# A change to a kernel

A Trainium2 kernel in raw Bass. Each change is traced through the code before it is run; then its result is given, and at the end why.

## The kernel

This version passes the check below. Parts that the changes do not touch are left out, as marked.

~~~python
from contextlib import ExitStack
import math
import numpy as np
import concourse.bass as bass
from concourse import mybir
F32, F32R = mybir.dt.float32, mybir.dt.float32r
I32, U32 = mybir.dt.int32, mybir.dt.uint32
ALU, ACT, AX = mybir.AluOpType, mybir.ActivationFunctionType, mybir.AxisListType
P = 128
HD = 64
HALF = 512
TOPK = 8
W = 32
G = P // W
REGION = 4096
# ... lines 16 to 23 left out
    def sb(self, name, shape, dt=F32):
        return self.stack.enter_context(self.nc.sbuf_tensor(f"{self.name}_{name}", shape, dt))
    def ps(self, name, shape, dt=F32):
        return self.stack.enter_context(self.nc.psum_tensor(f"{self.name}_ps_{name}", shape, dt))
    def sem(self, name):
        self.sems.append(self.nc.alloc_semaphore(f"{self.name}_{name}"))
        return self.sems[-1]
# ... lines 31 to 41 left out
def projections_pass(nc, ctxT, x, wkT, wvT, wqT, bk, bv, bq, xnst, kst, vst, qst):
    H, T = ctxT.shape
    C = H // P
    NB = T // HALF
    NH = H // HD
    ROUNDS, BANKS, PIECES, LN = C, 4, 4, HALF // P
# ... lines 48 to 52 left out
    with ExitStack() as st:
# ... lines 54 to 65 left out
        acc = s.ps("acc", [P, BANKS, HALF])
# ... lines 67 to 76 left out
        dve_passed, sp_passed = s.sem("dve_passed"), s.sem("sp_passed")
# ... lines 78 to 88 left out
        def is_first(t2, b):
# ... lines 90 to 124 left out
        with nc.Block() as block:
# ... lines 126 to 145 left out
                def body(p, t2, b):
                    after = following(p, t2, b)
                    if after is None:
                        return
                    if p == V and is_last(t2, b):
                        for j in range(2):
                            pool.wait_ge(xn_stored[j], 16 * LN * NB // 2)
                    load(*after)
                    if p < Q and is_first(t2, b):
                        for k in range(PIECES):
                            load_weights(pool, p + 1, 0, k)
                    if p < Q and is_last(t2, b):
                        for k in range(PIECES):
                            load_weights(pool, p + 1, 1, k)
                blocks(pool, body)
            @block.sync
            def _(sp):
# ... lines 163 to 168 left out
                def store(p, t2, b, g):
# ... lines 170 to 178 left out
                    for hh in range(2):
                        bh = t2 * NH + 2 * g + hh
                        for k, tile in enumerate((o_hi, o_lo)):
                            if p == K:
                                dst = kst[bass.ds(bh, 1), k * HD:(k + 1) * HD, cols]
                            else:
                                dst = qst[bass.ds(bh, 1), k, :, cols]
                            sp.dma_start(dst.rearrange("o d t -> (o d) t"), f32(tile[hh * HD:(hh + 1) * HD, q])).then_inc(stored[q], 16)
                def body(p, t2, b):
                    for g in range(ROUNDS):
                        store(p, t2, b, g)
                        if p == K and g % 2 == 0:
                            j, jb = norm_tile(t2, b, g), g // 2 % 2
                            sp.wait_ge(xn_done, j + 1)
                            sp.sem_inc(sp_passed, 1)
                            sp.dma_start(xnst[bass.ds(j * P, P), :], xn[:, jb]).then_inc(xn_stored[jb], 16)
                            if not (is_last(t2, b) and g // 2 + 2 >= LN):
                                load_x(j + 2, jb)
# ... lines 197 to 234 left out
                def body(p, t2, b):
                    after = following(p, t2, b)
                    if is_first(t2, b):
                        weights_high(p, 1, 0)
                        weights_high(p, 1, 1)
                    for g in range(ROUNDS):
                        evacuate(p, t2, b, g)
                        if is_first(t2, b) and g < 2:
                            weights_high(p, 1, 2 + g)
                        if after and g < PIECES:
                            high(*after, g)
                        if is_last(t2, b) and after and g in (3, 4):
                            weights_high(p + 1, 0, 2 * (g - 3))
                            weights_high(p + 1, 0, 2 * (g - 3) + 1)
                        if p == K and g % 2 == 0:
                            root(norm_tile(t2, b, g), g // 2 % 2)
# ... lines 251 to 300 left out
                def body(p, t2, b):
                    after = following(p, t2, b)
                    if is_first(t2, b):
                        weights_low(p, 1, 0)
                        weights_low(p, 1, 1)
                    for g in range(ROUNDS):
                        if after and after[0] == Q and g < PIECES:
                            turn(*after, g)
                        evacuate(p, t2, b, g)
                        if is_first(t2, b) and g < 2:
                            weights_low(p, 1, 2 + g)
                        if after and g < PIECES:
                            low(*after, g)
                        if is_last(t2, b) and after and g in (3, 4):
                            weights_low(p + 1, 0, 2 * (g - 3))
                            weights_low(p + 1, 0, 2 * (g - 3) + 1)
                        if p == K and g % 2 == 0:
                            layernorm(t2, b, g)
                blocks(dve, body)
            @block.tensor
            def _(pe):
                def body(p, t2, b):
                    n = number(p, t2, b)
                    for g in range(ROUNDS):
# ... lines 325 to 327 left out
                        for c in range(C):
# ... lines 329 to 341 left out
                            last = nc.tensor.matmul(o_, lo, mhi, start=False, stop=(c == C - 1))
                        last.then_inc(product_done, 1)
                blocks(pe, body)
def attention_pass(nc, kst, qst, vst, mask, ctxst, sums, rsums, B, S, woT, w_first, wo_hi, wo_lo, x, c_raw, r_t, x_t):
    NHB = kst.shape[0]
    NH, C, HV = NHB // B, S // P, S // HALF
    NPAIR = NHB // 2
    with ExitStack() as st:
# ... lines 350 to 356 left out
        H = NH * HD
# ... lines 358 to 380 left out
        with nc.Block() as block:
            @block.sync
            def _(sp):
                sp.dma_start(m_int[:], mask).then_inc(mask_in, 16)
                def load_scores(i, bt, b):
                    bh = bt * NH + 2 * i + b
                    sp.dma_start(f32(kt[:, b]), kst[bass.ds(bh, 1)].rearrange("o p t -> (o p) t")).then_inc(kq_in[b], 16)
                    for k, q in enumerate((qh, ql)):
                        for r in range(2):
                            sp.dma_start(f32(q[r * HD:(r + 1) * HD, b]),
                                         qst[bass.ds(bh, 1), k].rearrange("o p t -> (o p) t")).then_inc(kq_in[b], 16)
# ... lines 392 to 444 left out
            def pairs(eng, body):
# ... lines 446 to 457 left out
            def _(pe):
                def scores(pair, u):
# ... lines 460 to 465 left out
                    for h in range(HV):
                        cols = slice(h * HALF, (h + 1) * HALF)
                        nc.tensor.matmul(sc[:, u % 2, cols], kt[:, b, c * P:(c + 1) * P], qh[:, b, cols], start=True, stop=False)
                        last = nc.tensor.matmul(sc[:, u % 2, cols], kt[:, b, c * P:(c + 1) * P], ql[:, b, cols], start=False, stop=True)
                    last.then_inc(scores_done, 1)
                def values(pair, u, first):
# ... lines 472 to 477 left out
                    for h in range(HV):
# ... lines 479 to 481 left out
                        last = nc.tensor.matmul(o[:, b, cols], stationary(b, c, 1), p_hi[:, u % 2, cols], start=False, stop=(c == C - 1))
                    last.then_inc(values_done, 1)
# ... lines 484 to 486 left out
                def body(pair, bt, next_bt, first, i=None):
                    for u in range(U):
                        if u + AHEAD < U:
                            scores(pair, u + AHEAD)
                        elif next_bt is not None:
                            scores(pair + 1, u + AHEAD - U)
                        values(pair, u, first)
                pairs(pe, body)
            @block.scalar
            def _(act):
# ... lines 497 to 501 left out
                def high(n, u):
# ... lines 503 to 505 left out
                    nc.scalar.copy(p_hi[:, u % 2], p32[:, u % 2]).then_inc(hi_done, 1)
                exponential(0, 0)
                def weight_high(c, k):
# ... lines 509 to 511 left out
                    nc.scalar.copy(wo_hi[:, c, cols], w_raw[c][:, cols]).then_inc(w_hi_done, 1)
                def body(pair, bt, next_bt, first, i=None):
                    for u in range(U):
                        n = pair * U + u
                        if u < U - 1 or next_bt is not None:
                            exponential(n + 1, u + 1)
                        high(n, u)
                        if bt == SPLIT_AT and u % WP == 0:
                            weight_high(i, u // WP)
                pairs(act, body)
            @block.vector
            def _(dve):
# ... lines 524 to 529 left out
                def low(n, u):
                    dve.wait_ge(hi_done, n + 1)
                    nc.vector.tensor_tensor(p_lo[:, u % 2], p32[:, u % 2], f32(p_hi[:, u % 2]), ALU.subtract).then_inc(lo_done, 1)
# ... lines 533 to 536 left out
                for b in range(2):
                    z = (1 - b) * HD
                    nc.vector.memset(f32(v[:, b, :, z:z + HD]), float(np.float32(1.0 + 1e-8)))
                    last = nc.vector.memset(f32(v[:, b, :, z + 2 * HD:z + 3 * HD]), 0.0)
                last.then_inc(const_ready, 1)
# ... lines 542 to 544 left out
                nc.vector.tensor_scalar(m32[:], m32[:], 0.5, math.exp(CLIP), ALU.is_gt, ALU.mult).then_inc(m_done, 1)
# ... lines 546 to 549 left out
                def weight_low(c, k):
                    dve.wait_ge(w_hi_done, c * WP + k + 1)
                    cols = slice(k * WCOL, (k + 1) * WCOL)
                    nc.vector.tensor_tensor(wo_lo[:, c, cols], w_raw[c][:, cols], f32(wo_hi[:, c, cols]), ALU.subtract).then_inc(w_lo_done, 1)
# ... lines 554 to 558 left out
                def body(pair, bt, next_bt, first, i=None):
                    for u in range(U):
                        n = pair * U + u
                        if u + 1 < U:
                            clip(n + 1, u + 1, bt)
                        elif next_bt is not None:
                            clip(n + 1, 0, next_bt)
                        low(n, u)
                        if u == 2 and not first:
                            context(pair - 1, 1)
                        if u == C + 2:
                            context(pair, 0)
                        if bt == SPLIT_AT and u % WP == 2:
                            weight_low(i, u // WP)
                        if bt and i == NH // 2 - 1 and u == 5:
                            invert(bt - 1)
# ... lines 575 to 589 stand in the diff
        sums_t, rsums_t = s.sb("sums_t", [P, P]), s.sb("rsums_t", [P, P])
        c_hi, c_lo = s.sb("c_hi", [P, 2, C, P], F32R), s.sb("c_lo", [P, 2, C, P], F32R)
        d, x1, h2 = s.sb("d", [P, 2, H]), s.sb("x1", [P, 2, H]), s.sb("h2", [P, 2, H])
        shift = s.sb("shift", [P, 1])
# ... lines 594 to 597 left out
        HI_ROW, LO_ROW = slice(0, 1), slice(32, 33)
        rs_raw, rs_sb, eps = s.sb("rs_raw", [P, 1]), s.sb("rs", [P, 1]), s.sb("eps", [P, 1])
        ident, ones, before = s.sb("ident", [P, P]), s.sb("ones", [P, P]), s.sb("before", [P, P])
# ... lines 601 to 604 left out
        onehot, prod = s.sb("onehot", [P, 2, TOPK, E]), s.sb("prod", [P, TOPK, E])
        mask, seen = s.sb("mask", [P, 2, E]), s.sb("seen", [P, 2, E])
        token, slot_f, slot = s.sb("token", [P, 1]), s.sb("slot_f", [P, TOPK]), s.sb("slot", [P, 2, TOPK], I32)
        row_e, record = s.sb("row_e", [P, E]), s.sb("record", [P, 2, TOPK, 2])
# ... lines 609 to 615 stand in the diff
        c_in, x_in = [s.sem(f"c_in{i}") for i in range(2)], [s.sem(f"x_in{i}") for i in range(2)]
        consts_in, small_in, set_up, filled = s.sem("consts_in"), s.sem("small_in"), s.sem("set_up"), s.sem("filled")
        bo_zeroed, masks_ready, rs_ready, bo_ready, fill_ready = s.sem("bo_zeroed"), s.sem("masks_ready"), s.sem("rs_ready"), s.sem("bo_ready"), s.sem("fill_ready")
        cn_done, c_hi_done, c_lo_done, gemm_done, d_done = s.sem("cn_done"), s.sem("c_hi_done"), s.sem("c_lo_done"), s.sem("gemm_done"), s.sem("d_done")
# ... lines 620 to 624 left out
        pool_passed, dve_passed = s.sem("pool_passed"), s.sem("dve_passed")
# ... lines 626 to 629 left out
        last_batch = slice(NT - P // (H // HD), NT)
        REGIONS = table_regions(E)
        FILLS = REGIONS * REGION // (P * P)
        CONSTS = 2 + C
        def known(v):
            return isinstance(v, int)
        def tiles(eng, body):
# ... lines 637 to 640 left out
            with eng.Fori(2, NT // 2 - 1) as h:
# ... lines 642 to 649 left out
        with nc.Block() as block:
            @block.sync
            def _(sp):
                def load_context(i, b):
                    sp.dma_start(c_raw[:, b], ctx_v[:, :, bass.ds(i * P, P)]).then_inc(c_in[b], 16)
                    for k in range(2):
                        src = rsums[bass.ds(i, 1)].rearrange("o (c k) n -> k c (o n)", k=2)[k].partition_broadcast(HD)
                        sp.dma_start(r_t[k * HD:(k + 1) * HD, b], src).then_inc(c_in[b], 16)
                def load_x(i, b):
                    sp.dma_start(x_t[:, b], x[bass.ds(i * P, P), :]).then_inc(x_in[b], 16)
                for b in range(2):
                    sp.sem_inc(c_in[b], 48)
                    sp.sem_inc(x_in[b], 16)
# ... lines 663 to 668 left out
                def body(i, b, more_context, more):
                    if more_context:
                        sp.wait_ge(cn_done, i + 2)
                        load_context(i + 3, 1 - b)
                    sp.wait_ge(x1_done, i + 1)
                    if more:
                        load_x(i + 2, b)
                    sp.dma_start(acc[bass.ds(i * P, P), :], x1[:, b]).then_inc(stored[b], 16)
                    sp.wait_ge(h2_done, i + 1)
                    sp.dma_start(h2st[bass.ds(i * P, P), :], h2[:, b]).then_inc(stored[b], 16)
# ... lines 679 to 691 left out
                for k in range(NCOL):
                    at = row_at + 1 + k * P
                    sp.dma_start(dir_sb[0:1, at:at + P].rearrange("o (p q) -> o p q", q=1), row_i[:, k:k + 1]).then_inc(dir_stored, 16)
                sp.wait_ge(dir_stored, 16 * NCOL)
            @block.gpsimd
            def _(pool):
                nc.gpsimd.memset(f32(bo_rows[:]), 0.0).then_inc(bo_zeroed, 1)
                nc.gpsimd.memset(ident[:], 0.0).then_inc(set_up, 1)
                nc.gpsimd.memset(before[:], 1.0).then_inc(set_up, 1)
# ... lines 701 to 715 left out
                nc.gpsimd.iota(fill[:].bitcast(I32)[:, :, 0], pattern=[[1, P]], base=T, channel_multiplier=0).then_inc(fill_ready, 1)
                for dst, src in ((gamma_sb, row_broadcast(gamma, H)), (beta_sb, row_broadcast(beta, H))):
                    pool.dma_start(dst[:], src).then_inc(consts_in, 16)
                gate_rows = gateT.rearrange("(c s a) e -> c a s e", s=G, a=W)
                for c in range(C):
                    rows = slice(c % G * W, (c % G + 1) * W)
                    pool.dma_start(gate_sb[rows].rearrange("a (s h) e -> a h s e", s=G)[:, c // G], gate_rows[c]).then_inc(consts_in, 16)
# ... lines 723 to 726 left out
                for dst in (acc, h2st):
                    for k in range(C):
                        pool.dma_start(dst[T:T + P, k * P:(k + 1) * P], zeros[:]).then_inc(filled, 16)
                pool.wait_ge(filled, 16 * (FILLS + 2 * C))
                def scatter(j, b):
                    pool.wait_ge(slot_done, j + 1)
                    pool.sem_inc(pool_passed, 1)
                    for k in range(TOPK):
                        nc.gpsimd.indirect_dma_start(
                            out=table[:, :], out_offset=bass.IndirectOffsetOnAxis(ap=slot[:, b, k:k + 1], axis=0),
                            in_=record[:, b, k, :], in_offset=None).then_inc(scattered[b], 16)
# ... lines 738 to 743 left out
            def _(pe):
# ... lines 745 to 759 left out
                def transpose(j, b):
                    pe.wait_ge(h2_done, j + 1)
                    for c in range(C):
                        last = nc.tensor.transpose(tps[:, c], h2[:, b, c * P:(c + 1) * P], ident[:])
                    last.then_inc(t_done, 1)
                def logits_of(j):
# ... lines 766 to 770 left out
                    for c in range(C):
                        last = nc.tensor.matmul(lps[:, 0:E], h2T[:, c], gate_sb[:, c], start=(c == 0), stop=(c == C - 1))
                    last.then_inc(logits_done, 1)
# ... lines 774 to 777 left out
                def body(i, b, n, gemm, more, norm, router, slots):
                    if router:
                        transpose(i - 2, b)
                    if gemm:
                        product(i, b, 0)
                    if slots:
                        positions(i - 3, 1 - b)
                    if router:
                        logits_of(i - 2)
                    if gemm:
                        for h in range(1, HV):
                            product(i, b, h)
# ... lines 790 to 793 left out
            def _(act):
# ... lines 795 to 797 left out
                nc.scalar.copy(c_hi[:, 0], cn[:, 0]).then_inc(c_hi_done, 1)
                act.wait_ge(small_in, 32)
                act.wait_ge(bo_zeroed, 1)
                nc.scalar.copy(bo_rows[HI_ROW], bo_row[:]).then_inc(bo_ready, 1)
# ... lines 802 to 805 left out
                def body(i, b, n, gemm, more, norm, router, slots):
                    if router:
                        act.wait_ge(t_done, i - 1)
                        nc.scalar.copy(h2T[:], tps[:]).then_inc(h2T_done, 1)
                    if norm:
                        root(i - 1, 0)
                    if more:
# ... lines 813 to 815 left out
                        nc.scalar.copy(c_hi[:, 1 - b], cn[:, 1 - b]).then_inc(c_hi_done, 1)
# ... lines 817 to 833 left out
            def _(dve):
                def divide(b, n):
                    dve.wait_ge(c_in[b], 48 * (n + 1))
                    nc.vector.tensor_tensor(cn[:, b], c_raw[:, b], r_t[:, b], ALU.mult).then_inc(cn_done, 1)
                def context_low(i, b):
                    dve.wait_ge(c_hi_done, i + 1)
                    nc.vector.tensor_tensor(c_lo[:, b], cn[:, b], f32(c_hi[:, b]), ALU.subtract).then_inc(c_lo_done, 1)
                def carry_wait():
                    dve.sem_inc(dve_passed, 1)
# ... lines 843 to 853 left out
                def normalize(i, b, nth, more):
                    dve.wait_ge(d_done, i + 1)
                    moments(i, 0, d[:, b], 0, (lambda: divide(b, nth)) if more else (lambda: None))
                    nc.vector.scalar_tensor_tensor(out=scaled[:], in0=d[:, b], scalar=mv[:, 0, 0:1], in1=gamma_sb[:],
                                                   op0=ALU.subtract, op1=ALU.mult).then_inc(norm_step, 1)
                    dve.wait_ge(norm_step, NORM_STEPS * i + HV + 2)
                    dve.wait_ge(x_in[b], 16 * nth)
                    nc.vector.scalar_tensor_tensor(out=scaled[:], in0=scaled[:], scalar=rstd[:, 0], in1=x_t[:, b],
                                                   op0=ALU.mult, op1=ALU.add).then_inc(norm_step, 1)
# ... lines 863 to 865 left out
                    nc.vector.tensor_tensor(x1[:, b], scaled[:], beta_sb[:], ALU.add).then_inc(x1_done, 1)
                    dve.wait_ge(x1_done, i + 1)
                    moments(i, 1, x1[:, b], HV + 3, (lambda: context_low(i + 2, b)) if more else (lambda: None))
                    nc.vector.tensor_scalar(shift[:], mv[:, 1, 0:1], rstd[:, 1], -1.0, ALU.mult, ALU.mult).then_inc(shift_done, 1)
                def slot_rows(j, b):
                    dve.wait_ge(pos_done, j + 1)
                    nc.vector.tensor_tensor(row_e[:], pps[:, 0:E], rowbase[:], ALU.add).then_inc(slot_step, 1)
                def slot_products(j, b):
                    dve.wait_ge(slot_step, 3 * j + 1)
                    nc.vector.tensor_tensor(prod[:], onehot[:, b], row_e[:].unsqueeze(1).broadcast_to([P, TOPK, E]), ALU.mult).then_inc(slot_step, 1)
                def slot_sums(j, b):
                    dve.wait_ge(slot_step, 3 * j + 2)
                    nc.vector.tensor_reduce(slot_f[:], prod[:], AX.X, ALU.add).then_inc(slot_step, 1)
# ... lines 879 to 882 left out
                def route(j, b, done_before, before):
                    def step(k):
                        dve.wait_ge(route_step, ROUTE_STEPS * j + k)
# ... lines 886 to 897 left out
                    nc.vector.tensor_scalar(diff[:], top[:], top[:, 0:1], None, ALU.subtract).then_inc(diff_done, 1)
# ... lines 899 to 908 left out
                    nc.vector.tensor_reduce(mask[:, b], onehot[:, b].rearrange("p k e -> p e k"), AX.X, ALU.add).then_inc(mask_done, 1)
# ... lines 910 to 912 left out
                    nc.vector.tensor_tensor(seen[:, 1 - b], seen[:, b], mask[:, b], ALU.add).then_inc(seen_done, 1)
# ... lines 914 to 918 left out
                    nc.vector.tensor_scalar(record[:, b, :, 1], e8[:], rsum[:], None, ALU.mult).then_inc(record_done, 1)
                    nc.vector.tensor_copy(record[:].bitcast(I32)[:, b, :, 0], token[:].broadcast_to([P, TOPK])).then_inc(record_done, 1)
                    dve.wait_ge(record_done, 3 * j + 2)
                    nc.vector.tensor_scalar(token[:], token[:], float(P), None, ALU.add).then_inc(record_done, 1)
# ... lines 923 to 931 left out
                nc.vector.tensor_tensor(bo_rows[LO_ROW], bo_row[:], f32(bo_rows[HI_ROW]), ALU.subtract).then_inc(bo_ready, 1)
                dve.wait_ge(masks_ready, 7)
                nc.vector.tensor_scalar(rowbase[:], iota_e[:], float(REGION), float(REGION), ALU.mult, ALU.add).then_inc(seen_ready, 1)
                dve.wait_ge(seen_ready, 2)
                dve.wait_ge(consts_in, 16 * CONSTS)
                def body(i, b, n, gemm, more, norm, router, slot):
                    if norm:
                        normalize(i - 1, 1 - b, n + b, more)
                    elif more:
                        divide(1 - b, n + b)
                        context_low(i + 1, 1 - b)
                    before = (i - 3, 1 - b) if slot else None
                    if router:
                        route(i - 2, b, n - 1, before)
                    elif slot:
                        for part in (slot_rows, slot_products, slot_sums, slot_numbers):
                            part(*before)
                tiles(dve, body)
                steps = [0]
                def step(instruction):
                    instruction.then_inc(dir_step, 1)
                    steps[0] += 1
                    dve.wait_ge(dir_step, steps[0])
                dve.wait_ge(count_done, 1)
                step(nc.vector.tensor_scalar(cnt[:], pps[:, 0:E], float(P - 1), None, ALU.add))
                step(nc.vector.tensor_copy(tiles_i[:], cnt[:]))
                step(nc.vector.tensor_scalar(tiles_i[:], tiles_i[:], P.bit_length() - 1, None, ALU.arith_shift_right))
                step(nc.vector.tensor_copy(tiles_f[:], tiles_i[:]))
# ... lines 960 to 965 stand in the diff
                step(nc.vector.tensor_tensor(cmp[:], cmp[:], base[:].unsqueeze(1).broadcast_to([P, NCOL, E]), ALU.mult))
                step(nc.vector.tensor_reduce(first_of[:], cmp[:], AX.X, ALU.max))
                step(nc.vector.tensor_tensor(row_f[:], tile_id[:], first_of[:], ALU.subtract))
                step(nc.vector.tensor_scalar(row_f[:], row_f[:], float(P), None, ALU.mult))
                step(nc.vector.tensor_scalar(started[:], started[:], float(REGION), None, ALU.mult))
                step(nc.vector.tensor_tensor(row_f[:], row_f[:], started[:], ALU.add))
                step(nc.vector.tensor_copy(row_i[:], row_f[:]))
# ... lines 973 to 983 stand in the diff
        s = Scope(nc, st, "moe")
        raw_g, raw_u = raw_first
        raw_d = s.sb("raw_d", [P, CI, H])
# ... lines 987 to 996 stand in the diff
        turned, y_ps = s.ps("turned", [P, H]), s.ps("y", [P, H])
        xT_ps = turned[:].rearrange("p (g j b) -> p j g b", g=G, b=W)
        def by_group(tile):
            return tile[:].rearrange("p j (g b) -> p j g b", b=W)
        h2_quarters = h2st.rearrange("t (s n) -> (t s) n", s=G)
        raw_in = [s.sem(f"raw_in{i}") for i in range(3)]
        group_ready = s.sem("group_ready")
        ready, zeroed, pool_passed, sp_passed = s.sem("ready"), s.sem("zeroed"), s.sem("pool_passed"), s.sem("sp_passed")
# ... lines 1005 to 1013 stand in the diff
        GU = 2 * C // CHUNKS
        PIECES = GU + CI
        def pieces(b):
            for k, raw in enumerate((raw_g, raw_u)):
                for c in range(0, C, CHUNKS):
# ... lines 1019 to 1035 stand in the diff
                with eng.Fori(1, n) as j:
                    tile(base + j)
        with nc.Block() as block:
            @block.sync
            def _(sp):
                def record_groups(rows):
                    for k in range(G):
                        sp.dma_start(rec_g[k * W:(k + 1) * W], rows.rearrange("(g b) w -> b g w", b=W)).then_inc(rec_g_in, 16)
                record_groups(table[REGION:REGION + P, :])
                sp.dma_start(rec_w[:], table[REGION:REGION + P, :]).then_inc(rec_w_in, 16)
                for loaded in raw_in[:2]:
# ... lines 1047 to 1083 stand in the diff
                nc.gpsimd.memset(ident[:], 0.0).then_inc(ident_zeroed, 1)
                pool.wait_ge(ident_zeroed, 1)
# ... lines 1086 to 1091 stand in the diff
                    pool.wait_ge(rows_done, t + 1)
                    pool.sem_inc(pool_passed, 1)
                    for g in range(G):
# ... lines 1095 to 1117 stand in the diff
                pe.wait_ge(ready, 1)
                def down(t, b):
                    pe.wait_ge(hT_lo_done, t + 2)
                    pe.wait_ge(y_done, t + 2)
                    for h in range(HV):
                        cols = slice(h * HALF, (h + 1) * HALF)
                        for c in range(CI):
                            nc.tensor.matmul(y_ps[:, cols], hT_hi[:, c], d_hi[:, b, c, cols], start=(c == 0), stop=False)
                            nc.tensor.matmul(y_ps[:, cols], hT_hi[:, c], d_lo[:, b, c, cols], start=False, stop=False)
                            last = nc.tensor.matmul(y_ps[:, cols], hT_lo[:, c], d_hi[:, b, c, cols], start=False, stop=(c == CI - 1))
                    last.then_inc(down_done, 1)
                def tile(t, b, b_before, e=None):
                    pe.wait_ge(xT_lo_done, t + 1)
                    pe.wait_ge(hidden_done, t + 1)
                    for k, o in enumerate((gate_ps, up_ps)):
                        for c in range(C):
                            if e is not None and c % CHUNKS == 0:
                                pe.wait_ge(w_lo_done, PIECES * e + (k * C + c) // CHUNKS + 1)
                            nc.tensor.matmul(o[:, 0:I], xT_hi[:, c], gu_hi[:, b, k, c], start=(c == 0), stop=False)
                            nc.tensor.matmul(o[:, 0:I], xT_hi[:, c], gu_lo[:, b, k, c], start=False, stop=False)
                            last = nc.tensor.matmul(o[:, 0:I], xT_lo[:, c], gu_hi[:, b, k, c], start=False, stop=(c == C - 1))
                        last.then_inc(gu_done, 1)
                    down(t - 1, b_before)
                    pe.wait_ge(hidden_done, t + 2)
                    for c in range(CI):
                        last = nc.tensor.transpose(hT_ps[:, c], hidden[:, c * P:(c + 1) * P], ident[:])
                    last.then_inc(hT_done, 1)
                    if e is not None:
                        pe.wait_ge(w_lo_done, PIECES * e + PIECES)
                pe.wait_ge(zeroed, 3)
                def expert(e, b, has_next, has_second):
                    expert_tiles(pe, e, lambda t: tile(t, b, 1 - b, e), lambda t: tile(t, b, b))
                experts(pe, expert)
                last_tile = pe.value_load(dir_sb[0:1, last_at:last_at + 1], min_val=E - 1, max_val=MAX_TILES - 2)
                pe.wait_ge(hidden_done, last_tile + 2)
                pe.sem_inc(gu_done, 1)
                down(last_tile, (E - 1) % 2)
            @block.scalar
            def _(act):
                def split(e, b, lo, hi):
                    for n, (raw, loaded, high, low) in enumerate(pieces(b)):
                        if lo <= n < hi:
                            act.wait_ge(loaded, 16 * (e + 1))
                            nc.scalar.copy(high, raw).then_inc(w_hi_done, 1)
                def tokens_high(t):
                    act.wait_ge(turned_done, t + 1)
# ... lines 1164 to 1174 stand in the diff
                    act.dma_start(raw[:], src[bass.ds(e, 1)].rearrange("o (c p) i -> p (o c) i", p=P)).then_inc(raw_in[k], 16)
                def load_down(e):
                    act.wait_ge(w_lo_done, PIECES * (e - 1) + PIECES)
                    act.sem_inc(act_passed, 1)
                    act.dma_start(raw_d[:], w_down[bass.ds(e, 1)].rearrange("o (c p) i -> p (o c) i", p=P)).then_inc(raw_in[2], 16)
# ... lines 1180 to 1186 stand in the diff
                def tile(t):
                    tokens_high(t + 1)
# ... lines 1189 to 1202 stand in the diff
                        load_gate_up(e + 1, 0)
                        load_gate_up(e + 1, 1)
                act.sem_inc(y_done, 1)
                split(0, 0, 0, GU // 2)
                tokens_high(0)
                split(0, 0, GU // 2, PIECES)
                load_gate_up(1, 0)
                load_gate_up(1, 1)
# ... lines 1211 to 1221 stand in the diff
            def _(dve):
                def split(e, b, lo, hi):
                    for n, (raw, loaded, high, low) in enumerate(pieces(b)):
                        if lo <= n < hi:
                            dve.wait_ge(w_hi_done, PIECES * e + n + 1)
                            nc.vector.tensor_tensor(low, raw, f32(high), ALU.subtract).then_inc(w_lo_done, 1)
                def tokens_low(t):
                    dve.wait_ge(xT_hi_done, t + 1)
                    nc.vector.tensor_tensor(by_group(xT_lo), xT_ps, f32(by_group(xT_hi)), ALU.subtract).then_inc(xT_lo_done, 1)
                def token_rows(t):
                    dve.wait_ge(rec_g_in, 16 * G * (t + 1))
                    if not (isinstance(t, int) and t == 0):
                        dve.wait_ge(gathered, 16 * G * t)
                    nc.vector.tensor_scalar(rows[:], rec_g[:].bitcast(I32)[:, :, 0], float(G), group[:], ALU.mult, ALU.add).then_inc(rows_done, 1)
                def turn_tokens(t):
                    dve.wait_ge(gathered, 16 * G * (t + 1))
                    if not (isinstance(t, int) and t == 0):
                        dve.wait_ge(xT_lo_done, t)
                    nc.vector.transpose(turned[:], tokens[:]).then_inc(turned_done, 1)
                def tile(t, e=None, b=None):
                    dve.wait_ge(silu_done, t + 1)
# ... lines 1243 to 1249 stand in the diff
                        split(e, b, 0, 1)
                    turn_tokens(t + 2)
                    token_rows(t + 3)
                    if e is not None:
                        split(e, b, 1, 2)
                    dve.wait_ge(hT_hi_done, t + 1)
                    nc.vector.tensor_tensor(hT_lo[:], hT_ps, f32(hT_hi[:]), ALU.subtract).then_inc(hT_lo_done, 1)
                    if e is not None:
                        split(e, b, 2, GU)
                dve.sem_inc(hidden_done, 1)
                dve.sem_inc(hT_lo_done, 1)
                for k in range(G):
                    nc.vector.memset(group[k * W:(k + 1) * W], float(k)).then_inc(group_ready, 1)
                dve.wait_ge(group_ready, G)
# ... lines 1264 to 1274 left out
                def expert(e, b, has_next, has_second):
                    if has_next:
                        expert_tiles(dve, e, lambda t: tile(t, e + 1, 1 - b), tile)
                        split(e + 1, 1 - b, GU, PIECES)
                    else:
                        expert_tiles(dve, e, tile, tile)
                experts(dve, expert)
def cross_attention_and_experts(nc, x, ctxT, mask, wqT, bq, wkT, bk, wvT, bv, woT, bo, gamma, beta, rscale,
                                gateT, w_gate, w_up, w_down, out):
    H, T = ctxT.shape
    B, E = mask.shape[1], w_gate.shape[0]
    S, NH = T // B, H // HD
# ... lines 1287 to 1292 left out
    I = w_gate.shape[2]
    projections_pass(nc, ctxT, x, wkT, wvT, wqT, bk, bv, bq, xnst, kst, vst, qst)
    with ExitStack() as first_st:
# ... lines 1296 to 1298 left out
        dir_sb = first.sb("dir", [1, directory(E)[-1] + 1 + 3 * P], I32)
# ... lines 1300 to 1307 left out
def kernel(**inputs):
# ... lines 1309 to 1312 left out
    B, S, H = x.shape
# ... lines 1314 to 1342 left out
~~~

## The check

Each version is built for the chip and then run in the instruction-level simulator with its race detector on. The run must end, and the outputs must be finite and agree with the reference within bounds. A version can fail by a data race, a semaphore race, a deadlock, NaN or inf, wrong values, a read of memory that it has not written, or a refusal by the build. The simulator fills memory that was never written with NaN and refuses most reads of bytes that still belong to an earlier tile.

## Change 1, to the kernel above

~~~diff
--- before.py
+++ after.py
@@ -575,15 +575,15 @@
                 pairs(dve, body)
                 context(NPAIR - 1, 1)
 def directory(E):
-    n_at, base_at, last_at, row_at = 0, E, 2 * E, 2 * E + 1
-    return n_at, base_at, last_at, row_at
+    n_at, base_at, last_at, pairs_at, row_at = 0, E, 2 * E, 2 * E + 1, 2 * E + 2
+    return n_at, base_at, last_at, pairs_at, row_at
 def table_regions(E):
     return E + 4
 def output_pass(nc, ctxst, sums, rsums, w_hi, w_lo, c_raw, r_t, x_t, bo, gamma, beta, rscale, x, gateT, acc, h2st, table, dir_sb, raw_first, w_first):
     H, T = ctxst.shape
     C, NT, E, HV = H // P, T // P, gateT.shape[1], H // HALF
     NCOL = 3
-    n_at, base_at, last_at, row_at = directory(E)
+    n_at, base_at, last_at, pairs_at, row_at = directory(E)
     with ExitStack() as st:
         s = Scope(nc, st, "out")
         cn = s.sb("cn", [P, 2, C, P])
@@ -609,7 +609,7 @@
         fill, zeros = s.sb("fill", [P, P, 2]), s.sb("zeros", [P, P])
         tile_id, cmp, started = s.sb("tile_id", [P, NCOL]), s.sb("cmp", [P, NCOL, E]), s.sb("started", [P, NCOL])
         first_of, row_f, row_i = s.sb("first_of", [P, NCOL]), s.sb("row_f", [P, NCOL]), s.sb("row_i", [P, NCOL], I32)
-        cnt, tiles_i, tiles_f, upto, base = s.sb("cnt", [P, E]), s.sb("tiles_i", [P, E], I32), s.sb("tiles_f", [P, E]), s.sb("upto", [P, E]), s.sb("base", [P, E])
+        cnt, tiles_i, tiles_f, upto, base, total_i, pairs_f, odd = s.sb("cnt", [P, E]), s.sb("tiles_i", [P, E], I32), s.sb("tiles_f", [P, E]), s.sb("upto", [P, E]), s.sb("base", [P, E]), s.sb("total_i", [P, 1], I32), s.sb("pairs_f", [P, 1]), s.sb("odd", [P, 1])
         o = s.ps("o", [P, 2, H])
         tps, lps, pps = s.ps("tps", [P, C, P]), s.ps("lps", [P, HALF]), s.ps("pps", [P, HALF])
         sums_in, inverted, inverses_stored = s.sem("sums_in"), s.sem("inverted"), s.sem("inverses_stored")
@@ -960,6 +960,15 @@
                 step(nc.vector.tensor_scalar(tiles_f[:], tiles_f[:], 1.0, None, ALU.max))
                 step(nc.vector.tensor_tensor_scan(upto[:], ones[:, 0:E], tiles_f[:], 0.0, ALU.mult, ALU.add))
                 step(nc.vector.tensor_tensor(base[:], upto[:], tiles_f[:], ALU.subtract))
+                last = slice(E - 1, E)
+                step(nc.vector.tensor_scalar(pairs_f[:], upto[:, last], 1.0, None, ALU.add))
+                step(nc.vector.tensor_copy(total_i[:], pairs_f[:]))
+                step(nc.vector.tensor_scalar(total_i[:], total_i[:], 1, None, ALU.arith_shift_right))
+                step(nc.vector.tensor_copy(pairs_f[:], total_i[:]))
+                step(nc.vector.tensor_scalar(odd[:], pairs_f[:], 2.0, None, ALU.mult))
+                step(nc.vector.tensor_tensor(odd[:], odd[:], upto[:, last], ALU.subtract))
+                step(nc.vector.tensor_tensor(tiles_f[:, last], tiles_f[:, last], odd[:], ALU.add))
+                step(nc.vector.tensor_tensor(upto[:, last], upto[:, last], odd[:], ALU.add))
                 step(nc.vector.tensor_tensor(cmp[:], base[:].unsqueeze(1).broadcast_to([P, NCOL, E]),
                                              tile_id[:].unsqueeze(2).broadcast_to([P, NCOL, E]), ALU.is_le))
                 step(nc.vector.tensor_reduce(started[:], cmp[:], AX.X, ALU.add))
@@ -973,11 +982,12 @@
                 step(nc.vector.tensor_copy(dir_sb[0:1, n_at:n_at + E], tiles_f[0:1, :]))
                 step(nc.vector.tensor_copy(dir_sb[0:1, base_at:base_at + E], base[0:1, :]))
                 step(nc.vector.tensor_scalar(dir_sb[0:1, last_at:last_at + 1], upto[0:1, E - 1:E], -1.0, None, ALU.add))
+                step(nc.vector.tensor_copy(dir_sb[0:1, pairs_at:pairs_at + 1], pairs_f[0:1, :]))
                 nc.vector.memset(dir_sb[0:1, row_at:row_at + 1], 0).then_inc(dir_done, 1)
 def experts_pass(nc, h2st, table, dir_sb, raw_first, w_gate, w_up, w_down, acc):
     E, H, I = w_gate.shape
     C, CI, HV = H // P, I // P, H // HALF
-    n_at, base_at, last_at, row_at = directory(E)
+    n_at, base_at, last_at, pairs_at, row_at = directory(E)
     NDIR = dir_sb.shape[1]
     MAX_TILES = NDIR - row_at - 1
     with ExitStack() as st:
@@ -987,10 +997,10 @@
         gu_hi, gu_lo = s.sb("gu_hi", [P, 2, 2, C, I], F32R), s.sb("gu_lo", [P, 2, 2, C, I], F32R)
         d_hi, d_lo = s.sb("d_hi", [P, 2, CI, H], F32R), s.sb("d_lo", [P, 2, CI, H], F32R)
         tokens, xT_hi, xT_lo = s.sb("tokens", [P, H]), s.sb("xT_hi", [P, C, P], F32R), s.sb("xT_lo", [P, C, P], F32R)
-        silu, hidden = s.sb("silu", [P, I]), s.sb("hidden", [P, I])
+        hidden = s.sb("hidden", [P, I])
         hT_hi, hT_lo = s.sb("hT_hi", [P, CI, P], F32R), s.sb("hT_lo", [P, CI, P], F32R)
-        y = s.sb("y", [P, H])
-        rec_g, rec_w, rec_s = s.sb("rec_g", [P, G, 2]), s.sb("rec_w", [P, 2]), s.sb("rec_s", [P, 2])
+        y = s.sb("y", [P, 2, H])
+        rec_g, rec_w, rec_s = s.sb("rec_g", [P, G, 2]), s.sb("rec_w", [P, 2]), s.sb("rec_s", [P, 2, 2])
         group, rows = s.sb("group", [P, 1]), s.sb("rows", [P, G], I32)
         ident = s.sb("ident", [P, P])
         gate_ps, up_ps, hT_ps = s.ps("gate", [P, HALF]), s.ps("up", [P, HALF]), s.ps("hT", [P, HALF // P, P])[:, 0:CI]
@@ -1005,9 +1015,10 @@
         rows_done, turned_done, ident_zeroed = s.sem("rows_done"), s.sem("turned_done"), s.sem("ident_zeroed")
         act_passed = s.sem("act_passed")
         w_hi_done, w_lo_done = s.sem("w_hi_done"), s.sem("w_lo_done")
-        rec_g_in, rec_w_in, rec_s_in, gathered, added = s.sem("rec_g_in"), s.sem("rec_w_in"), s.sem("rec_s_in"), s.sem("gathered"), s.sem("added")
+        rec_g_in, rec_w_in, gathered = s.sem("rec_g_in"), s.sem("rec_w_in"), s.sem("gathered")
+        rec_s_in, added = [s.sem(f"rec_s_in{b}") for b in range(2)], [s.sem(f"added{b}") for b in range(2)]
         xT_hi_done, xT_lo_done = s.sem("xT_hi_done"), s.sem("xT_lo_done")
-        gu_done, silu_done, hidden_done = s.sem("gu_done"), s.sem("silu_done"), s.sem("hidden_done")
+        y_free, gu_done, silu_done, hidden_done = s.sem("y_free"), s.sem("gu_done"), s.sem("silu_done"), s.sem("hidden_done")
         hT_done, hT_hi_done, hT_lo_done = s.sem("hT_done"), s.sem("hT_hi_done"), s.sem("hT_lo_done")
         down_done, y_done = s.sem("down_done"), s.sem("y_done")
         CHUNKS = C // 2
@@ -1019,17 +1030,14 @@
                     yield raw[:, c:c + CHUNKS], raw_in[k], gu_hi[:, b, k, c:c + CHUNKS], gu_lo[:, b, k, c:c + CHUNKS]
             for c in range(CI):
                 yield raw_d[:, c], raw_in[2], d_hi[:, b, c], d_lo[:, b, c]
-        def experts(eng, body, peel=False):
-            if peel:
-                body(0, 0, True, True)
-                body(1, 1, True, True)
-            with eng.Fori(1 if peel else 0, E // 2 - 1) as h:
+        def experts(eng, body):
+            with eng.Fori(0, E // 2 - 1) as h:
                 body(2 * h, 0, True, True)
                 body(2 * h + 1, 1, True, True)
             body(E - 2, 0, True, False)
             body(E - 1, 1, False, False)
         def expert_tiles(eng, e, first_tile, tile):
-            n = eng.value_load(dir_sb[0:1, bass.ds(n_at + e, 1)], min_val=1, max_val=REGION // P)
+            n = eng.value_load(dir_sb[0:1, bass.ds(n_at + e, 1)], min_val=1, max_val=REGION // P + 1)
             base = eng.value_load(dir_sb[0:1, bass.ds(base_at + e, 1)], min_val=0, max_val=MAX_TILES - 64)
             first_tile(base)
             with eng.If(n > 1):
@@ -1047,37 +1055,43 @@
                     sp.sem_inc(loaded, 16)
                 sp.dma_start(raw_d[:], w_down[0].rearrange("(c p) i -> p c i", p=P)).then_inc(raw_in[2], 16)
                 last_tile = sp.value_load(dir_sb[0:1, last_at:last_at + 1], min_val=E - 1, max_val=MAX_TILES - 2)
+                pairs = sp.value_load(dir_sb[0:1, pairs_at:pairs_at + 1], min_val=E // 2, max_val=MAX_TILES // 2 - 4)
                 def record_rows(t):
                     row = sp.value_load(dir_sb[0:1, bass.ds(row_at + 1 + t, 1)], min_val=0, max_val=table.shape[0] - P)
                     return table[bass.ds(row, P), :]
                 def record(dst, t, sem):
-                    sp.dma_start(dst[:], record_rows(t)).then_inc(sem, 16)
+                    sp.dma_start(dst, record_rows(t)).then_inc(sem, 16)
                 for t in range(3):
                     sp.wait_ge(rows_done, t + 1)
                     record_groups(record_rows(t + 1))
-                def tile(t, is_first=False):
+                def tile(h, t, before):
                     sp.wait_ge(hidden_done, t + 2)
                     sp.sem_inc(sp_passed, 1)
-                    record(rec_w, t + 1, rec_w_in)
-                    if not is_first:
-                        sp.wait_ge(added, 16 * t)
-                    sp.sem_inc(sp_passed, 1)
-                    record(rec_s, t - 1, rec_s_in)
+                    record(rec_w[:], t + 1, rec_w_in)
+                    if not isinstance(h, int):
+                        sp.wait_ge(added[before], 16 * h)
+                    sp.sem_inc(y_free, 1)
+                    record(rec_s[:, before], t - 1, rec_s_in[before])
                     sp.wait_ge(rows_done, t + 4)
                     sp.sem_inc(sp_passed, 1)
                     record_groups(record_rows(t + 4))
-                def expert(e, b, has_next, has_second):
-                    expert_tiles(sp, e, lambda t: tile(t, isinstance(e, int) and e == 0), tile)
-                experts(sp, expert, peel=True)
-                sp.wait_ge(added, 16 * last_tile + 16)
-                record(rec_s, last_tile, rec_s_in)
+                tile(0, 0, 1)
+                tile(0, 1, 0)
+                with sp.Fori(1, pairs) as h:
+                    tile(h, 2 * h, 1)
+                    tile(h, 2 * h + 1, 0)
+                sp.wait_ge(added[1], 16 * pairs)
+                sp.sem_inc(y_free, 1)
+                record(rec_s[:, 1], last_tile, rec_s_in[1])
                 sp.wait_ge(rec_w_in, 16 * last_tile + 32)
                 sp.sem_inc(sp_passed, 1)
                 sp.wait_ge(rec_g_in, 16 * G * last_tile + 5 * 16 * G)
                 sp.sem_inc(sp_passed, 1)
                 sp.wait_ge(gathered, 16 * G * last_tile + 4 * 16 * G)
                 sp.sem_inc(sp_passed, 1)
-                sp.wait_ge(added, 16 * last_tile + 32)
+                sp.wait_ge(added[1], 16 * pairs + 16)
+                sp.sem_inc(sp_passed, 1)
+                sp.wait_ge(added[0], 16 * pairs)
                 sp.sem_inc(sp_passed, 1)
             @block.gpsimd
             def _(pool):
@@ -1086,6 +1100,7 @@
                 nc.gpsimd.affine_select(out=ident[:], in_=ident[:], compare_op=ALU.not_equal, fill=1.0, base=0,
                                         pattern=[[-1, P]], channel_multiplier=1).then_inc(ready, 1)
                 last_tile = pool.value_load(dir_sb[0:1, last_at:last_at + 1], min_val=E - 1, max_val=MAX_TILES - 2)
+                pairs = pool.value_load(dir_sb[0:1, pairs_at:pairs_at + 1], min_val=E // 2, max_val=MAX_TILES // 2 - 4)
                 def gather(t):
                     pool.wait_ge(turned_done, t)
                     pool.sem_inc(pool_passed, 1)
@@ -1095,23 +1110,25 @@
                         nc.gpsimd.indirect_dma_start(
                             out=tokens[:, g * (H // G):(g + 1) * (H // G)], out_offset=None, in_=h2_quarters,
                             in_offset=bass.IndirectOffsetOnAxis(ap=rows[:, g:g + 1], axis=0)).then_inc(gathered, 16)
-                def add(t):
-                    pool.wait_ge(rec_s_in, 16 * (t + 2))
+                def add(h, t, b):
+                    pool.wait_ge(rec_s_in[b], 16 * (h + 1))
                     pool.sem_inc(pool_passed, 1)
                     pool.wait_ge(y_done, t + 3)
                     pool.sem_inc(pool_passed, 1)
                     nc.gpsimd.indirect_dma_start(
-                        out=acc[:, :], out_offset=bass.IndirectOffsetOnAxis(ap=rec_s[:].bitcast(I32)[:, 0:1], axis=0),
-                        in_=y[:], in_offset=None, compute_op=ALU.add).then_inc(added, 16)
+                        out=acc[:, :], out_offset=bass.IndirectOffsetOnAxis(ap=rec_s[:, b].bitcast(I32)[:, 0:1], axis=0),
+                        in_=y[:, b], in_offset=None, compute_op=ALU.add).then_inc(added[b], 16)
                 pool.wait_ge(ready, 1)
                 gather(0)
                 nc.gpsimd.memset(f32(d_lo[:, 1]), 0.0).then_inc(zeroed, 1)
                 gather(1)
                 gather(2)
-                with pool.Fori(0, last_tile + 1) as t:
-                    gather(t + 3)
-                    add(t - 1)
-                add(last_tile)
+                with pool.Fori(0, pairs) as h:
+                    gather(2 * h + 3)
+                    add(h, 2 * h - 1, 1)
+                    gather(2 * h + 4)
+                    add(h, 2 * h, 0)
+                add(pairs, last_tile, 1)
             @block.tensor
             def _(pe):
                 pe.sem_inc(hT_done, 1)
@@ -1164,11 +1181,10 @@
                     if not (isinstance(t, int) and t == 0):
                         act.wait_ge(gu_done, 2 * t)
                     nc.scalar.copy(by_group(xT_hi), xT_ps).then_inc(xT_hi_done, 1)
-                def output(t, is_first=False):
+                def output(t):
                     act.wait_ge(down_done, t + 2)
-                    if not is_first:
-                        act.wait_ge(added, 16 * (t + 1))
-                    nc.scalar.copy(y[:], y_ps[:]).then_inc(y_done, 1)
+                    act.wait_ge(y_free, t + 2)
+                    nc.scalar.copy(y[:, bass.ds((t + 2) % 2, 1)].rearrange("p o h -> p (o h)"), y_ps[:]).then_inc(y_done, 1)
                 def load_gate_up(e, k):
                     act.wait_ge(w_lo_done, PIECES * (e - 1) + (k + 1) * GU // 2)
                     raw, src = ((raw_g, w_gate), (raw_u, w_up))[k]
@@ -1180,7 +1196,7 @@
                 def gated(t):
                     act.wait_ge(gu_done, 2 * t + 1)
                     act.wait_ge(hidden_done, t + 1)
-                    nc.scalar.activation(silu[:], gate_ps[:, 0:I], ACT.Silu).then_inc(silu_done, 1)
+                    nc.scalar.activation(hidden[:], gate_ps[:, 0:I], ACT.Silu).then_inc(silu_done, 1)
                 def turned_high(t):
                     act.wait_ge(hT_done, t + 2)
                     nc.scalar.copy(hT_hi[:], hT_ps).then_inc(hT_hi_done, 1)
@@ -1189,14 +1205,14 @@
                     turned_high(t)
                     output(t - 1)
                     gated(t + 1)
-                def first_tile(t, e, b, more, is_first):
+                def first_tile(t, e, b, more):
                     tokens_high(t + 1)
                     split(e, b, 0, 1)
                     load_down(e)
                     split(e, b, 1, 2)
                     turned_high(t)
                     split(e, b, 2, 3)
-                    output(t - 1, is_first)
+                    output(t - 1)
                     split(e, b, 3, GU)
                     gated(t + 1)
                     if more:
@@ -1211,11 +1227,11 @@
                 gated(0)
                 def expert(e, b, has_next, has_second):
                     if has_next:
-                        expert_tiles(act, e, lambda t: first_tile(t, e + 1, 1 - b, has_second, isinstance(e, int) and e == 0), tile)
+                        expert_tiles(act, e, lambda t: first_tile(t, e + 1, 1 - b, has_second), tile)
                         split(e + 1, 1 - b, GU, PIECES)
                     else:
                         expert_tiles(act, e, tile, tile)
-                experts(act, expert, peel=True)
+                experts(act, expert)
                 last_tile = act.value_load(dir_sb[0:1, last_at:last_at + 1], min_val=E - 1, max_val=MAX_TILES - 2)
                 output(last_tile)
             @block.vector
@@ -1243,7 +1259,7 @@
                     dve.wait_ge(gu_done, 2 * t + 2)
                     dve.wait_ge(hT_done, t + 1)
                     dve.wait_ge(rec_w_in, 16 * (t + 1))
-                    nc.vector.scalar_tensor_tensor(out=hidden[:], in0=silu[:], scalar=rec_w[:, 1:2], in1=up_ps[:, 0:I],
+                    nc.vector.scalar_tensor_tensor(out=hidden[:], in0=hidden[:], scalar=rec_w[:, 1:2], in1=up_ps[:, 0:I],
                                                    op0=ALU.mult, op1=ALU.mult).then_inc(hidden_done, 1)
                     tokens_low(t + 1)
                     if e is not None:
~~~

### Trace

1. The hunks in order.
- `directory` gains `pairs_at = 2E+1`; `row_at` moves to `2E+2`; both unpackings follow.
- New SBUF tiles `total_i`, `pairs_f`, `odd`, each [P,1].
- Eight DVE steps compute `pairs_f` and add `odd` to the last column of `tiles_f` and `upto`; `pairs_f` is copied to `dir_sb`.
- `silu` is removed; `y` becomes [P,2,H], `rec_s` [P,2,2].
- `rec_s_in` and `added` become pairs; `y_free` is new.
- `experts` loses `peel`; the bound on `n` rises by 1.
- SP and Pool loop over `pairs`, using slots 1 and 0.
- ACT `output` waits on `y_free` and writes slot `(t+2)%2`; Silu writes `hidden`.
- DVE multiplies `hidden` in place.

2. Directory size. `dir_sb` has `directory(E)[-1] + 1 + 3*P` entries, so it follows `row_at`, and `MAX_TILES` stays 384. `pairs_at` is written under `step`, before the memset that raises `dir_done`. It is read only in the next pass.

3. Pair arithmetic. With total N, `pairs = (N+1)>>1` and `odd = 2*pairs - N`. N=41 gives pairs 21, odd 1, `last_tile` 41. N=40 gives pairs 20, odd 0, `last_tile` 39. So `last_tile = 2*pairs - 1` always. The converted value is an exact integer, and the int shift has a scalar immediate on an I32 SBUF tile, which is a legal DVE operand. `base` is computed before the padding and is unchanged.

4. The padded tile belongs to expert E-1. Its row is `(tile_id - first_of)*P + started*REGION`, the next 128 rows after that expert's last tile. Those rows hold the `fill` records unless tokens were scattered there. `FILLS` covers all `E + 4` regions. `fill` names rows T..T+127, which are distinct and are zeroed in `acc` and `h2st`. The extra tile gathers zeros and adds zeros to padding rows. The prefetch `record_rows(t + 4)` reaches one tile further, and with `last_tile` under 376 it stays inside 384 entries.

5. SP counts. `tile(0,0,1)` loads record -1 into slot 1, so `rec_s_in[1]` becomes 16. `tile(0,1,0)` loads record 0 into slot 0, so `rec_s_in[0]` becomes 16. Pool `add(0,-1,1)` waits `rec_s_in[1] >= 16` and `add(0,0,0)` waits `rec_s_in[0] >= 16`. At h=1, `tile(1,2,1)` waits `added[1] >= 16`, which is add(-1), and then overwrites slot 1 with record 1. `tile(1,3,0)` waits `added[0] >= 16`. The tail waits `added[1] >= 16*pairs`; slot 1 has seen adds h=0..pairs-1 by then. `add(pairs,last_tile,1)` waits `16*(pairs+1)`, which is pairs loads plus the tail load. The final waits `16*pairs+16` and `16*pairs` match the totals. Each slot has one DMA in flight per semaphore.

6. `y` slots. `output(t)` waits `y_free >= t+2`. SP tile t' raises `y_free` to t'+1, so this is SP tile t+1, which has waited for the add of tile t-2. Parity: output(-1) writes slot 1 and add(-1) reads slot 1; output(0) writes slot 0 and add(0) reads slot 0. output(1) follows SP tile 2, which waited `added[1] >= 16`, the completion of add(-1) that read slot 1. `output(last_tile)` needs `2*pairs+1`, which the tail increment gives. The overwrite of `y` is ordered in every trip.

7. Deadlock? SP tile t+1 needs `hidden_done >= t+3`, DVE's multiply for tile t+1. `output(t)` sits in ACT tile t+1, after `gated(t+1)`, which ACT tile t issued. SP tile t also needs `rows_done >= t+4`, from `token_rows(t+3)` in DVE tile t. That needs gather(t+2). Pool orders gather(t+2) after add(t-3), and add(t-3) needs output(t-3). All of these lie earlier, so no cycle forms. `rec_w_in` for DVE tile t+1 comes from SP tile t, whose first wait is on DVE tile t only.

8. `hidden` in place. The new writer is ACT `gated(t)`, and the prior reader is PE's transposes of tile t-1, which raise `hT_done` to t+1 after the initial increment. `gated(t+1)` follows `turned_high(t)` on ACT, and `turned_high(t)` has `act.wait_ge(hT_done, t + 2)`, which is the transposes of tile t. In `first_tile` the same order holds. `act.wait_ge(hidden_done, t + 1)` orders Silu after DVE's earlier write. DVE waits `silu_done >= t+1` before its in-place multiply, whose input and output patterns are identical, with one PSUM input. PE transposes wait `hidden_done >= t+2`. The trailing `gated(last_tile+1)` also follows `turned_high(last_tile)`. This place closes on the `hT_done` wait.

9. The dynamic slot `bass.ds((t + 2) % 2, 1)` gives ACT a register-offset fp32 SBUF output. In `output`, t always comes from a loaded value. The offset moves along the free axis in whole fp32 elements and takes the values 0 or 1, so it is inside `y`.

10. Space. `y` grows by H*4 bytes per partition, and `silu` frees I*4. The sizes are not printed, so the total cannot be formed.

11. The waits that left with the old code. Before the change, `sp.wait_ge(added, 16 * t)` preceded the load of record t-1. That meant add(t-2) had completed before add(t-1) could pass its `rec_s_in` wait. Every accumulating DMA into `acc` was therefore complete before the next one was issued. Are consecutive adds still ordered?
- add(0) waits `rec_s_in[0] >= 16` and `y_done >= 3`.
- The record load in `tile(0,1,0)` skips the `added` wait because h is an int.
- output(0) waits `y_free >= 2`, from that same tile, and `down_done >= 2`.
- In the loop, add(t) follows only `added` of tile t-2, through SP.
- Between add(t-1) and add(t), Pool runs gather(t+4), whose waits are on `turned_done` and `rows_done`. Neither depends on `added`.
- PE `down(t)` waits `y_done`, which counts ACT's copy, not the DMA.

No line orders add(t) after the completion of add(t-1).

12. Do the two adds touch the same bytes? Both name `out=acc[:, :]`, with rows taken from `rec_s`. Each token is routed to `TOPK = 8` experts. At an expert boundary the last tile of e and the first tile of e+1 can hold the same token. Partly filled tiles also carry `fill` records naming rows T+p by position, so two consecutive partial tiles, or a partial tile and the padded tile, share padding rows. The Trainium skill, "DMA: Bandwidth & Descriptors", states that two DMAs through one queue are not ordered. It also states that an accumulating DMA beside another access to the same bytes can lose a write, even from the same ring, unless the earlier DMA's semaphore is awaited. The pair add(t-1), add(t) is such an unordered read-modify-write on DRAM.

13. Weighing. The counts, the slot reuse, the padding tile and the in-place `hidden` all close on quoted lines. A refusal for space or for the register slot is possible but not shown by the printed code. The missing order between consecutive accumulations into `acc` holds on every schedule, since no semaphore chain links them, and they overlap in rows. The version is expected to fail by a data race on `acc`.

Verdict before the run: it fails with a data race (chance of passing: 30 in 100).

### Result

The version failed with a data race.

~~~text
RaceCondition: Single-core race (core 0)
READ(out) without proper synchronization with prior op WRITE(out) that updates moe_added0 to 272, but this READ only waited on moe_added0 >= 256 since its last clear or decrement (120 increments before that are not counted). Both are SDMA packets (numbered per (queue, engine) ring, over the whole run, in the order their producers registered them): prior is packet #605 on SWDGE queue 0 (qPoolDynamic) engine 2; current is packet #610 on SWDGE queue 0 (qPoolDynamic) engine 2: same ring (engine 2), but no packet from #605 up to (not including) #610 carries DMB, and a bit on the later packet itself [cut]
Prior Instruction I-15564 :  PL DMACopy out=[dt.float32@out_set:[[1024, 4224], [1, 1024]]] in=[dt.float32@moe_y_set:[[2048, 128], [1, 1024]], dt.int32@moe_rec_s_set:[[4, 128], [1, 1]], R[Pool_last_index_15562]] queue=qPoolDynamic mode=Copy oob_is_err=True cce_op=AluOpType.add single_packet=False ant_dge_precooked=False  update:S[moe_added0]+=16
Current Instruction I-15539 :  PL DMACopy out=[dt.float32@out_set:[[1024, 4224], [1, 1024]]] in=[dt.float32@moe_y_set+1024:[[2048, 128], [1, 1024]], dt.int32@moe_rec_s_set+2:[[4, 128], [1, 1]], R[Pool_last_index_15537]] queue=qPoolDynamic mode=Copy oob_is_err=True cce_op=AluOpType.add single_packet=False ant_dge_precooked=False  update:S[moe_added1]+=16
~~~

## Trying a fix

Step 11 found this, with step 12: I-15564 is the slot 0 add raising `moe_added0` to 272, I-15539 the next slot 1 add, ordered only after 256. `add` must itself await the other slot's full count, `16 * (h + 1 - b)`. The message is cut.

~~~diff
--- before.py
+++ after.py
@@ -1114,4 +1114,6 @@
                     pool.wait_ge(rec_s_in[b], 16 * (h + 1))
                     pool.sem_inc(pool_passed, 1)
+                    pool.wait_ge(added[1 - b], 16 * (h + 1 - b))
+                    pool.sem_inc(pool_passed, 1)
                     pool.wait_ge(y_done, t + 3)
                     pool.sem_inc(pool_passed, 1)
~~~

Slot 1's add waits for h earlier slot 0 adds, slot 0's for h + 1 slot 1 adds, and the tail for `pairs` slot 0 adds. Each count is already issued, so no deadlock forms, and later increments follow the wait on Pool. Both slots of `y` stay in use. The remaining risk is a second fault hidden by the first, such as the in-place `hidden` or a wrong value in the padded tile; the counts traced there close. Chance of passing: 87 in 100.

The patched version passed the check.

The run confirms that the wait on the other slot's count clears the race with no deadlock; the patched version was not run on a chip. The patch cures the fault and keeps both slots of `y`. It gives up the overlap of consecutive adds. "`add` must itself await" is too strong: a wait in SP's `tile` on the full count of `added[1 - before]`, before the `rec_s` load, would also serve, with one on `added[0]` before the `rec_s` load in SP's tail (not run).

## Why change 1 failed

In the kernel before the change, `sp.wait_ge(added, 16 * t)` held the load of record t-1 until add(t-2) had completed, which serialised all adds.

The deciding rule is in the Trainium skill, "DMA: Bandwidth & Descriptors": sharing a queue or engine does not order two DMAs, and an accumulate beside another write of the same bytes can lose one. A chip could lose additions where a token is in both tiles (not run).

The trace in hindsight. Steps 11 and 12 decided it and named the real cause. One statement in step 11 is false: "Neither depends on `added`". gather(t+4) waits `rows_done >= t+5`, from `token_rows(t+4)`, which needs SP tile t's `record_groups`, issued after its wait on add(t-3). That chain still misses add(t-1), so the finding stands. Step 4's fill coverage and step 12's padding rows "by position" rested on left-out lines. The message does not show which rows collide. The build accepted the space total (step 10) and the register slot of `y` (step 9). The patched version changes only Pool's `add`, which gains a wait and a `pool_passed` increment; the other code of steps 2 to 9 is unchanged.

To carry over. When a buffer and its completion semaphore are split into two slots, check what else the single wait ordered. For accumulating DMAs that can touch the same bytes, in DRAM or in SBUF, each must still be ordered after the previous one's completion, including the other slot's.
